# A change to a kernel

A Trainium2 kernel in raw Bass. Each change is traced through the code before it is run; then its result is given, and at the end why.

## The inputs

From the reference program:

~~~python
kernel_name = 'mk_prb_d2_jaxref_r8_a19ec6'
~~~

The reference program's inputs, by name, type and shape:

~~~text
L0_attn_qz: float32 [8, 512, 128]
L0_attn_ternary_factor_u: float32 [1024, 128]
L0_attn_ternary_factor_v: float32 [1024, 128]
L0_ffn_Wr: float32 [8, 128]
L0_ffn_Wqkv: float32 [8, 128, 384]
L0_ffn_Wo: float32 [8, 128, 128]
L1_attn_Wq: float32 [128, 64]
L1_attn_Wk: float32 [128, 64]
L1_attn_Wv: float32 [128, 64]
L1_attn_Wo: float32 [64, 128]
L1_attn_UL0: float32 [4, 4]
L1_attn_UL1: float32 [8, 8]
L1_attn_UL2: float32 [16, 8]
L1_attn_UL3: float32 [32, 8]
L1_attn_VR0: float32 [4, 4]
L1_attn_VR1: float32 [8, 8]
L1_attn_VR2: float32 [16, 8]
L1_attn_VR3: float32 [32, 8]
L1_attn_UR0: float32 [4, 4]
L1_attn_UR1: float32 [8, 8]
L1_attn_UR2: float32 [16, 8]
L1_attn_UR3: float32 [32, 8]
L1_attn_VL0: float32 [4, 4]
L1_attn_VL1: float32 [8, 8]
L1_attn_VL2: float32 [16, 8]
L1_attn_VL3: float32 [32, 8]
L1_ffn_w_gate: int32 [384, 128]
L1_ffn_w_up: int32 [384, 128]
L1_ffn_w_down: int32 [128, 384]
~~~

## The kernel

This version passes the check below. Parts that the changes do not touch are left out, as marked.

~~~python
from contextlib import ExitStack
import concourse.bass as bass
import numpy as np
from concourse import mybir
F32 = mybir.dt.float32
F32R = mybir.dt.float32r
I32 = mybir.dt.int32
ALU = mybir.AluOpType
ACT = mybir.ActivationFunctionType
AX = mybir.AxisListType
P = 128
B, T, D = 8, 512, 128
TB = T // P
EPS = 1e-5
C, R = 16, 64
PAIRS = C // 2
FACTOR_SCALE = 0.03125
E, KSEL = 8, 64
NROT = 64
EW = 3 * P + 2 * NROT + P
MASKED = -3.0e38
NPICK = 2 + 2 * E
DH, LEAF = 64, 4
LEVELS = [(4, 4, 8), (8, 8, 4), (16, 8, 2), (32, 8, 1)]
NF = 7
ROUNDS = 6
HIDDEN = 384
# ... lines 28 to 30 left out
F_BANKS = 4
# ... lines 32 to 45 left out
    return sum((kind in BY_ACT) == own for kind, _ in L1_STEPS[:STEP_AT[step] + 1])
X_PARTS = 4
X_PART = B // X_PARTS
# ... lines 49 to 53 left out
assert sum(L1_IN_HALF) == NL
PREP_IN_HALF = [("pu", "pv", "pj"), ("tu", "tv")]
PREP_K = {"pu": 1, "pv": 2, "tu": 3, "tv": 4}
# ... lines 57 to 63 stand in the diff
        steps, preps = steps[1:], preps[1:]
    if h == L1_AT["norm", 0]:
        work = [w for w in work if w[0] != "norm"] + [("norm", 0)]
    return work
# ... lines 68 to 71 left out
Y_AT = [L1_AT[("C", 1) if r == 0 else ("D", r + 1)] + 1 for r in range(ROUNDS)]
MIDDLE = [middle_of(h) for h in range(HALVES)]
X_BANKS = 3
X_ORDER = []
for _h in range(HALVES):
    X_ORDER += MIDDLE[_h] + [("y", r) for r in range(ROUNDS) if Y_AT[r] == _h]
while len(X_ORDER) % X_BANKS:
# ... lines 79 to 85 stand in the diff
        user = X_ORDER[(n - back) % len(X_ORDER)]
        if user[0] != "none" and among(user):
            return user, back > n
    assert False, work
def prep_index(g, k):
    return k - 1 if isinstance(g, int) and g < 0 else g * 4 + 3 + k
def build(nc, io):
    ctx = ExitStack()
    with ctx:
        def sb(name, shape, dt=F32):
            return ctx.enter_context(nc.sbuf_tensor(name, shape, dt))
        def sem(name):
            return ctx.enter_context(nc.semaphore(name))
        psum = ctx.enter_context(nc.psum_tensor("psum", [P, 8, 512], F32))
        bank = [psum[:, n] for n in range(8)]
        f_bank = bank[0:F_BANKS]
        o_bank = bank[4]
        x_banks = bank[5:8]
        last_banks, last_y_bank = [bank[6]] + bank[0:6], bank[7]
        def x_bank(work):
            return x_banks[X_AT[work] % X_BANKS]
        x_all = sb("x_all", [P, B, TB, D])
        xn1T = sb("xn1T", [P, B + 1, T])
        ident = sb("ident", [P, P])
        ones = sb("ones", [P, 512])
        kqv_hl = sb("kqv_hl", [P, 2, 2 * P], F32R)
        wo2 = sb("wo2", [P, D])
        top_w, bot_w = sb("top_w", [P, ROUNDS, DH]), sb("bot_w", [P, ROUNDS, DH])
        zsel = sb("zsel", [P, 1])
        wd = sb("wd", [P, HC, D])
        NA, NB_, ND = NF * P, NF * P, (NF - 2) * P
        e_str = sb("e_str", [P, NA + NB_ + ND], F32R)
# ... lines 118 to 124 stand in the diff
        mv1, ve1, rstd1 = sb("mv1", [P, B, TB, 2]), sb("ve1", [P, B, TB]), sb("rstd1", [P, B, TB])
        powc = sb("powc", [P, 1])
        sel_r = sb("sel_r", [P, TB, E * KSEL], F32R)
        idle = sb("idle", [P, 1])
        xn_s = sb("xn_s", [P, TB, D])
        sums = sb("sums", [P, 2, 2])
        small = sb("small", [P, 8])
        def view(a, shape):
            if len(shape) == 2:
                return a.rearrange("p (a b) -> p a b", a=shape[0])
# ... lines 135 to 142 stand in the diff
        u_w, v_w = sb_early("u_w", [P, PAIRS * D]), sb_early("v_w", [P, PAIRS * D])
        uT_w, vT_w = sb_early("uT_w", [P, C * R]), sb_early("vT_w", [P, C * R])
        wg, wu = sb_early("wg", [P, HIDDEN]), sb_early("wu", [P, HIDDEN])
        upper = sb_early("upper", [P, UPPER])
        picked_hl = sb_early("picked_parts", [P, 2, 2, T], F32R)
        at, at_upper = [0], [0]
        def take(*shape):
            n = int(np.prod(shape))
            at[0] += n
            assert at[0] <= ARENA, at[0]
            return view(arena[:, at[0] - n:at[0]], shape)
        def take_upper(*shape):
            n = int(np.prod(shape))
            at_upper[0] += n
            assert at_upper[0] <= UPPER, at_upper[0]
# ... lines 158 to 172 stand in the diff
        t2q, t2k = take_upper(T), take_upper(T)
        qf, kf = take_upper(T), take_upper(T)
        v_s, s1, ptT, avT = (take_upper(TB, P) for _ in range(4))
        y_s = take_upper(2, TB, P)
        nmax, rsum, rinv = take_upper(TB), take_upper(TB), take_upper(TB)
        at_upper[0] = mark
        wr_w = take_upper(E)
        wr_b = take_upper(B * (E * B + 1))
# ... lines 181 to 188 stand in the diff
        values_hl = [picked_hl[:, 1, par, 0:TB * NPICK].rearrange("p (k c) -> p k c", k=TB) for par in range(2)]
        tk_val, tk_work, tk_mask, tk_pos, tk_rank = (xgT[0:E * B, e].rearrange("p b k -> p (b k)") for e in range(5))
        tk_m8 = small[0:E * B, 0:8]
        at[0] = 2 * E * B * KSEL
        e_raw = take(NA + NB_ + ND)
        wi = take(3 * HIDDEN).bitcast(I32)
        kqv_raw = take(2 * P)
        at[0] = 0
        u_raw, v_raw = take(T), take(T)
        u_tok, v_tok = take(2, TB, P), take(2, TB, P)
        th_first = [take(4, T), take(4, T)]
        gT = take(T)
# ... lines 201 to 206 stand in the diff
        w_hl = [sb(n, [P, 2, PAIRS * D], F32R) for n in ("u_w_hl", "v_w_hl")]
        uv_hl = [sb(n, [P, 2, C * R], F32R) for n in ("uT_hl", "vT_hl")]
        gu_hl = [sb(n, [P, 2, HIDDEN], F32R) for n in ("gate_hl", "up_hl")]
        th_second = sb("th_second", [P, 4, T])
        def th_of(un):
            half, blk = un // TB, un % TB
            tiles = th_first[half % 2] if blk < 2 else th_second
            return tiles[:, blk % 2 * 2:blk % 2 * 2 + 2]
        xn1_hl, xn2_hl = sel_r[:, 0:2], sel_r[:, 2:4]
        s_stage, s_const = sem("stage_loaded"), sem("consts_loaded")
        s_x = [sem(f"x_part{n}_loaded") for n in range(X_PARTS)]
        s_first = sem("first_consts_loaded")
        s_hi, s_parts = sem("weights_high"), sem("weight_parts_ready")
        s_x1, s_x2 = sem("xn1_parts_ready"), sem("xn2_parts_ready")
        s_prep_w, s_ones, s_powc = sem("weights_split"), sem("ones_set"), sem("powc_set")
        s_stats, s_rstd = sem("stats_ready"), sem("rstd_ready")
        s_xn, s_xT, s_xnT = sem("xn_ready"), sem("xn_transposed"), sem("xn1T_ready")
        s_wr, s_lg = sem("router_weights_spread"), sem("logits_done")
        s_ex, s_tk, s_tkT, s_rv = sem("router_exp"), sem("topk_done"), sem("topk_transposed"), sem("ranks_ready")
        s_sel, s_gath, s_gx = sem("sel_ready"), sem("gathered"), sem("gather_copied")
        s_we, s_wo = [sem("expert_w0"), sem("expert_w1")], [sem("expert_wo0"), sem("expert_wo1")]
        s_q3, s_rope, s_vd, s_vs = sem("qkr_done"), sem("rope_done"), sem("expert_v_done"), sem("expert_v_copied")
        s_sc, s_sm, s_pexp, s_pt, s_ptc = (sem(n) for n in ("scores_done", "shifted", "probs_ready", "probsT_done", "probsT_copied"))
        s_av, s_avc, s_yd, s_ys = (sem(n) for n in ("av_done", "av_copied", "expert_y_done", "expert_y_scaled"))
# ... lines 231 to 237 stand in the diff
        s_us, s_vs_rdy = sem("u_parts_ready"), sem("v_parts_ready")
        s_f, s_th, s_out, s_oe = sem("scores_full"), sem("tanh_done"), sem("unit_done"), sem("o_evacuated")
        s_oh = sem("o_high_ready")
        s_lf, s_la, s_ld = sem("l1_bank_full"), sem("l1_emptied_by_act"), sem("l1_emptied_by_dve")
        def wait_emptied(engine, step, L):
            if step[0] in BY_ACT:
                engine.wait_ge(s_la, L * N_ACT + emptied_before(step))
            else:
                engine.wait_ge(s_ld, (L + 1) * N_DVE + emptied_before(step))
        s_stats2, s_rstd2, s_xn2 = sem("l1_stats"), sem("l1_rstd"), sem("l1_xn")
        s_min, s_exp, s_stk, s_tanh = sem("l1_min"), sem("l1_exp"), sem("l1_stack"), sem("l1_tanh")
        s_y, s_yadd, s_ysb = sem("l1_y"), sem("l1_y_added"), sem("l1_y_copied")
        s_st = sem("stored")
# ... lines 251 to 260 left out
        def pairs(fori, body, tail=0):
            for n in range(2):
                body(n, n)
            fori(1, (B - tail) // 2, lambda m: [body(m * 2 + par, par) for par in range(2)])
            for n in range(B - tail, B):
                body(n, n % 2)
        def lagged(fori, first, second):
# ... lines 268 to 275 left out
            second(B - 1, 1)
        def fori_of(engine):
            def fori(lo, hi, body):
                with engine.Fori(lo, hi) as m:
                    body(m)
            return fori
        def later(n):
# ... lines 283 to 288 stand in the diff
            for h in range(X_PARTS):
                part = slice(h * X_PART, (h + 1) * X_PART)
                sp.dma_start(x_all[:, part], io["x"][part].rearrange("b (k p) d -> p b k d", p=P)).then_inc(s_x[h], 16)
                if h == 0:
                    for dst, src in first_consts:
                        sp.dma_start(dst[:], src).then_inc(s_first, 16)
            for dst, src in consts + phase_consts:
                sp.dma_start(dst[:], src).then_inc(s_const, 16)
            for par in range(2):
                sp.dma_start(we[:, par], io["we"][par, :, 0:EW - P]).then_inc(s_we[par], 16)
                sp.dma_start(wo_e[:, par], io["we"][par, :, EW - P:EW]).then_inc(s_wo[par], 16)
            def load_qkv(n, par):
                sp.wait_ge(s_vd, n + 1)
                sp.dma_start(we[:, par], io["we"][n + 2, :, 0:EW - P]).then_inc(s_we[par], 16)
            def load_wo(n, par):
                sp.wait_ge(s_yd, n + 1)
                sp.dma_start(wo_e[:, par], io["we"][n + 2, :, EW - P:EW]).then_inc(s_wo[par], 16)
            sp.wait_ge(s_prep_w, 1)
# ... lines 307 to 313 stand in the diff
            with sp.Fori(0, E // 2 - 2) as m:
                for par in range(2):
                    n = m * 2 + par
                    load_wo(n, par)
                    move_rows(n, m, par)
                    load_qkv(n + 2, par)
            for par in range(2):
                load_wo(E - 4 + par, par)
# ... lines 322 to 330 stand in the diff
            pool.memset(powc[:], -0.5).then_inc(s_powc, 1)
            pool.memset(ones[:], 1.0).then_inc(s_ones, 1)
            pool.memset(xn1T[:, B, :], 0.0).then_inc(s_ones, 1)
            pool.wait_ge(s_powc, 1)
            for h in range(X_PARTS):
                part = slice(h * X_PART, (h + 1) * X_PART)
                pool.wait_ge(s_stats, h + 1)
                pool.tensor_tensor(rstd1[:, part], ve1[:, part], powc[:].unsqueeze(2).broadcast_to([P, X_PART, TB]), ALU.pow)\
# ... lines 339 to 345 left out
            pool.tensor_copy(e_str[:], e_raw[:]).then_inc(s_hi, 1)
            pool.wait_ge(s_hi, 1)
# ... lines 348 to 350 left out
            pool.tensor_scalar(wd[:], wi_v[:, 2].rearrange("p (h d) -> p h d", h=HC), W_SCALE, None, ALU.mult).then_inc(s_hi, 1)
            pool.wait_ge(s_hi, 2)
            pool.tensor_copy(e_swp[64:128, :], e_raw[64:128, :]).then_inc(s_hi, 1)
            pool.wait_ge(s_hi, 3)
            pool.tensor_tensor(e_swp[0:64, :], e_raw[0:64, :], e_str[0:64, :], ALU.subtract).then_inc(s_hi, 1)
            pool.wait_ge(s_hi, 4)
            for lo, n in ((2 * P, NA), (NA + 2 * P, NA + NB_), (NA + NB_, NA + NB_ + ND)):
                ins = pool.tensor_tensor(e_str[64:128, lo:n], e_raw[64:128, lo:n], e_str[64:128, lo:n], ALU.subtract)
# ... lines 359 to 378 stand in the diff
        @block.vector
        def _(dve):
            chain = [0, 0]
            def link(ins):
                ins.then_inc(s_chain, 1)
                chain[1] += 1
                dve.wait_ge(s_chain, chain[0] + chain[1])
            def carry():
                nc.vector.memset(idle[:], 0.0)
            def loop(lo, hi, links, body):
                first = chain[0] + chain[1]
                with dve.Fori(lo, hi) as n:
                    chain[0], chain[1] = (n - lo if lo else n) * links + first, 0
                    body(n)
                    assert chain[1] == links, chain
                chain[0], chain[1] = first + (hi - lo) * links, 0
# ... lines 395 to 412 left out
            def part_statistics(h):
                part = slice(h * X_PART, (h + 1) * X_PART)
# ... lines 415 to 423 left out
                nc.vector.tensor_scalar(ve1[:, part], mv1[:, part, :, 1], EPS, None, ALU.add).then_inc(s_stats, 1)
            def part_rows(h):
                dve.wait_ge(s_rstd, h + 1)
                for n in range(h * X_PART, (h + 1) * X_PART):
                    if n >= 2:
                        dve.wait_ge(s_xT, n - 1)
                    normalised(xn_g[:, n % 2], n, mv1[:, n, :, 0:1], rstd1[:, n].unsqueeze(2)).then_inc(s_xn, 1)
# ... lines 431 to 435 left out
            nc.vector.tensor_copy(wr_b.rearrange("p (b s) -> p b s", b=B)[:, :, 0:E * B:B],
                                  wr_w.unsqueeze(1).broadcast_to([P, B, E])).then_inc(s_wr, 1)
# ... lines 438 to 448 left out
            for n in range(2):
                dve.wait_ge(s_xT, B - 1 + n)
                normalised(xn_g[:, n], n, mv1[:, n, :, 0:1], rstd1[:, n].unsqueeze(2)).then_inc(s_xg, 1)
# ... lines 452 to 460 left out
            nc.vector.tensor_tensor(tk_rank, tk_pos, tk_mask, ALU.mult).then_inc(s_tk, 1)
            rank_of, value_of = (rvT[:, a].rearrange("p k (e b) -> p k e b", e=E) for a in range(2))
            dve.wait_ge(s_rv, 1)
            def gather(n, par):
# ... lines 465 to 474 left out
                for k in range(TB):
                    ins = nc.vector.tensor_tensor(sels[par][:, k].rearrange("p (e q) -> p e q", e=E),
                                                  rk_s[:, par, k].unsqueeze(2).broadcast_to([P, E, KSEL]),
                                                  iota1.unsqueeze(1).broadcast_to([P, E, KSEL]), ALU.is_equal)
                dve.wait_ge(s_xgh, n + 1)
                nc.vector.tensor_tensor(xn_hl[:, par, 1], xn, xn_hl[:, par, 0], ALU.subtract).then_inc(s_sel, 1)
            gather(0, 0)
# ... lines 482 to 487 stand in the diff
                    dve.wait_ge(s_ymv[par], m * 32)
                nc.vector.tensor_tensor(y_s[:, par], bank[7][:].rearrange("p (a m) -> p a m", a=TB),
                                        rinv.unsqueeze(2).broadcast_to([P, TB, P]), ALU.mult).then_inc(s_ys, 1)
            def expert(n, par, m):
# ... lines 492 to 503 left out
                nc.vector.tensor_tensor(kf[0:64], kf[0:64], t2k[0:64], ALU.add).then_inc(s_rope, 1)
# ... lines 505 to 512 left out
                nc.vector.tensor_scalar(nmax[:], nmax[:], -1.0, None, ALU.mult).then_inc(s_sm, 1)
# ... lines 514 to 521 left out
            dve.wait_ge(s_ys, E - 1)
# ... lines 523 to 527 left out
            def prep_u(g, q, par):
                dve.wait_ge(s_prep_free, prep_index(g, 1) + 1)
                if q is not None:
                    dve.wait_ge(s_f, (q - 1) * 16)
                split(u_raw, u_hl, par).then_inc(s_us, 1)
            def prep_v(g, par):
                dve.wait_ge(s_prep_free, prep_index(g, 2) + 1)
                split(v_raw, v_hl, par).then_inc(s_vs_rdy, 1)
# ... lines 536 to 551 stand in the diff
                  .then_inc(s_oe, 1)
            def add_y(r, L):
                bk = x_bank(("y", r))
                dve.wait_ge(s_y, L * ROUNDS + r + 1)
# ... lines 556 to 561 left out
            def split2(src, stk):
                link(nc.vector.tensor_copy(stk[:], src[:]))
                nc.vector.tensor_tensor(stk[64:128], src[64:128], stk[64:128], ALU.subtract).then_inc(s_stk, 1)
            def l1_statistics(L):
                wait_emptied(dve, ("back", 0), L)
                link(variances(L, mv_s))
                nc.vector.tensor_scalar(ve[:], mv_s[:, :, 1], EPS, None, ALU.add).then_inc(s_stats2, 1)
            def l1_rows(L):
                dve.wait_ge(s_rstd2, L + 1)
                normalised(xn_s, L, mv_s[:, :, 0:1], rstd_s[:].unsqueeze(2)).then_inc(s_xn2, 1)
            def l1(step, L, bk):
                kind, f = step
                s = L * NL + STEP_AT[step]
                if kind == "back":
                    dve.wait_ge(s_lf, s + 1)
                    nc.vector.tensor_tensor(x_all[:, L], bk[:].rearrange("p (k d) -> p k d", k=TB), x_all[:, L],
                                            ALU.add).then_inc(s_ld, 1)
                elif kind == "kq":
                    wait_emptied(dve, ("norm", 0), L)
                    nc.vector.tensor_tensor(xn2_hl[:, 1], xn2T[:], xn2_hl[:, 0], ALU.subtract).then_inc(s_x2, 1)
# ... lines 582 to 584 left out
                    nc.vector.scalar_tensor_tensor(kf32[:], bk[:], 0.0, kexp[:], ALU.max, ALU.add).then_inc(s_ld, 1)
# ... lines 586 to 588 left out
                    nc.vector.tensor_tensor(k_stk[64:128], kf32[0:64], k_stk[0:64], ALU.subtract).then_inc(s_stk, 1)
                    nc.vector.tensor_tensor(q_stk[0:64], kf32[64:128], q_stk[64:128], ALU.subtract).then_inc(s_stk, 1)
# ... lines 591 to 593 left out
                elif kind == "A":
                    dve.wait_ge(s_lf, s + 1)
                    wait_emptied(dve, ("B", f), L)
                    nc.vector.tensor_tensor(ab[:], bk[:], (bs6 if f == NF - 1 else bs)[:], ALU.mult).then_inc(s_ld, 1)
                    wait_emptied(dve, step, L)
                    link(nc.vector.tensor_tensor_scan(pre[:], ones[:], ab[:], 0.0, ALU.mult, ALU.add))
                elif kind in "CD":
                    r, half = round_of(kind, f)
# ... lines 602 to 604 left out
                    nc.vector.tensor_tensor(pc[half][:, r % 2], bk[:], pre[:], ALU.mult).then_inc(s_ld, 1)
# ... lines 606 to 616 left out
                elif kind == "gate":
# ... lines 618 to 620 left out
                    nc.vector.scalar_tensor_tensor(gated[:], tg[:], 1.0, bk[:], ALU.add, ALU.mult).then_inc(s_ld, 1)
                elif kind == "up":
# ... lines 623 to 625 left out
                    nc.vector.scalar_tensor_tensor(hid[f], gated[:], 0.5, bk[:], ALU.mult, ALU.mult).then_inc(s_ld, 1)
                elif kind == "down":
                    dve.wait_ge(s_lf, s + 1)
                    wait_emptied(dve, ("yo", 0), L)
                    nc.vector.tensor_tensor(x_all[:, L], bk[:].rearrange("p (k d) -> p k d", k=TB), x_all[:, L],
                                            ALU.add).then_inc(s_ld, 1)
# ... lines 632 to 671 stand in the diff
                    for step in L1_STEPS:
                        l1(step, i - 1, last_banks[STEP_AT[step] % len(last_banks)])
                        if step == ("back", 0):
                            l1_statistics(i - 1)
                            l1_rows(i - 1)
                    return
                for h in range(HALVES):
# ... lines 679 to 686 stand in the diff
                        elif work[0] == "pj":
                            if some_before:
                                add_g(i, j)
                        elif not is_prep(work) and second:
                            l1(work, i - 1, x_bank(work))
# ... lines 692 to 694 left out
                    if second and h == L1_AT["back", 0]:
# ... lines 696 to 698 left out
                    for r in range(ROUNDS):
                        if second and Y_AT[r] == h:
                            add_y(r, i - 1)
# ... lines 702 to 708 stand in the diff
            def copy(dst, src):
                return nc.scalar.activation(dst, src, ACT.Copy)
            def transposed(n, par):
                act.wait_ge(s_xT, n + 1)
                copy(xn1T[:, n], bank[par][:]).then_inc(s_xnT, 1)
            pairs(fori_of(act), transposed)
            act.wait_ge(s_lg, 1)
            nc.scalar.activation(tk_work, bank[2][0:E * B], ACT.Exp, scale=-1.0).then_inc(s_ex, 1)
            act.wait_ge(s_tkT, 1)
            copy(rvT[:].rearrange("p a k c -> p (a k c)"), bank[2][:]).then_inc(s_rv, 1)
            def picked(n, par):
# ... lines 720 to 722 left out
                copy(picks[:, n], bank[4 + par][:, 0:(E // 2) * NPICK]).then_inc(s_gx, 1)
# ... lines 724 to 729 left out
            def attended(n, first):
# ... lines 731 to 733 left out
                copy(ptT[:].rearrange("p a m -> p (a m)"), bank[5][:]).then_inc(s_ptc, 1)
# ... lines 735 to 737 left out
                copy(avT[:].rearrange("p a m -> p (a m)"), bank[6][:]).then_inc(s_avc, 1)
            def expert(n, par):
# ... lines 740 to 744 left out
                copy(kf[64:128], bank[1][64:128]).then_inc(s_qk_hi, 1)
# ... lines 746 to 748 left out
                copy(v_s[:].rearrange("p a m -> p (a m)"), bank[3][:]).then_inc(s_vs, 1)
# ... lines 750 to 759 left out
            def prep_raw(g, k, raw, total, par, q, bk):
                act.wait_ge(s_prep_full, prep_index(g, k) + 1)
                if not (isinstance(g, int) and g < 0):
                    act.wait_ge(s_us if k == 1 else s_vs_rdy, g + 1)
                    act.wait_ge(s_prep_full, prep_index(g, 1))
                if q is not None:
                    act.wait_ge(s_oe, (q - 1) * 2)
                nc.scalar.activation(raw[:], bk[:], ACT.Copy, accum_out=total[:, par:par + 1]).then_inc(s_prep_free, 1)
            def prep_tok(g, k, tok, par, q, bk):
                act.wait_ge(s_prep_full, prep_index(g, k) + 1)
                if q is not None:
                    act.wait_ge(s_out, (q - 1) * 8)
                copy(tok[:, par].rearrange("p k c -> p (k c)"), bk[:]).then_inc(s_prep_free, 1)
            def tanh_unit(i, un):
                at = 2 * un % F_BANKS
# ... lines 775 to 778 left out
                nc.scalar.activation(th_of(un), psum[:, at:at + 2], ACT.Tanh, scale=0.5 * FACTOR_SCALE ** 2).then_inc(s_th, 2)
            def l1(step, L, bk):
# ... lines 781 to 789 left out
                elif kind == "v":
                    act.wait_ge(s_lf, s + 1)
                    act.wait_ge(s_stk, L * 3 + 2)
                    copy(kf32[:], bk[:]).then_inc(s_la, 1)
                elif kind == "B":
# ... lines 795 to 797 left out
                    if f == NF - 1:
# ... lines 799 to 801 left out
                elif kind == "gate":
                    act.wait_ge(s_lf, s + 1)
                    if f:
# ... lines 805 to 814 stand in the diff
                        l1(step, i - 1, last_banks[STEP_AT[step] % len(last_banks)])
                        if step == ("up", 0):
                            act.wait_ge(s_y, i * ROUNDS)
                            copy(y_sb[:], last_y_bank[:]).then_inc(s_ysb, 1)
                    return
                for h in range(HALVES):
# ... lines 821 to 825 left out
                    for work in MIDDLE[h]:
                        if work[0] == "pu":
                            prep_raw(g, 1, u_raw, sums[:, 1], (j + 1) % 2, q, x_bank(work))
                        elif work[0] == "pv":
                            prep_raw(g, 2, v_raw, sums[:, 0], (j + 1) % 2, q, x_bank(work))
                        elif work[0] == "tu":
# ... lines 832 to 838 stand in the diff
                            tanh_unit(i + 1, ahead - PAIRS * UNITS)
                        else:
                            tanh_unit(i, ahead)
# ... lines 842 to 844 left out
            with act.Fori(1, B) as i:
# ... lines 846 to 848 left out
        def _(pe):
            def mm(out, lhsT, rhs, start=True, stop=True):
                return nc.tensor.matmul(out, lhsT, rhs, start=start, stop=stop)
# ... lines 852 to 906 left out
            def expert_out(n, par, m, first):
                pe.wait_ge(s_avc, n + 1)
                pe.wait_ge(s_wo[par], m * 16 + 16)
                if not first:
                    pe.wait_ge(s_ys, n)
# ... lines 912 to 914 left out
            def expert(n, par, m):
# ... lines 916 to 922 left out
                mm(bank[2][:], w[:, 2 * P:3 * P], xg).then_inc(s_q3, 1)
                mm(bank[0][:], w[:, 0:P], xg).then_inc(s_q3, 1)
                mm(bank[1][:], w[:, P:2 * P], xg).then_inc(s_q3, 1)
# ... lines 926 to 951 left out
            def product(bk, w_parts, cols, x_parts):
                mm(bk[:], w_parts[:, 0, cols], x_parts[:, 0], True, False)
                mm(bk[:], w_parts[:, 0, cols], x_parts[:, 1], False, False)
                return mm(bk[:], w_parts[:, 1, cols], x_parts[:, 0], False, True)
            def wait_bank(work, i, second):
                def emptied(user, i):
                    kind, n = user
# ... lines 959 to 964 stand in the diff
                        pe.wait_ge(s_yadd, (i - 1) * ROUNDS + n + 1)
                    else:
                        wait_emptied(pe, user, i - 1)
                user, in_batch_before = bank_user_before(work, lambda w: second or is_prep(w) and w != ("pj", 0))
                if not second and in_batch_before:
                    return
                emptied(user, i - 1 if in_batch_before else i)
                if in_batch_before and not is_prep(user):
                    user, _ = bank_user_before(work, is_prep)
                    emptied(user, i - 1)
            def prep(g, k, j, batch, bk):
                pair = slice(j * P, (j + 1) * P)
                if k in (1, 2) and isinstance(g, int) and g < 0:
                    ins = mm(bk[:], (uT_w if k == 1 else vT_w)[:, pair], xn1T[:, 0])
# ... lines 979 to 984 stand in the diff
                    for t in range(TB):
                        ins = nc.tensor.transpose(bk[:, t * P:(t + 1) * P], (u_raw if k == 3 else v_raw)[:, t * P:(t + 1) * P],
                                                  ident[:])
                ins.then_inc(s_prep_full, 1)
            def project(g, j, bk):
                pe.wait_ge(s_oe, g * 2)
                was = (j - 1) % PAIRS
                passes = [(o, a, b) for o in range(2) for a, b in ((0, 0), (0, 1), (1, 0))]
# ... lines 993 to 998 stand in the diff
                if u == 0:
                    pe.wait_ge(s_us, i * PAIRS + j + 1)
                    pe.wait_ge(s_vs_rdy, i * PAIRS + j + 1)
                if not (isinstance(i, int) and i == 0 and 2 * un < F_BANKS):
                    pe.wait_ge(s_th, i * 128 + 2 * un + 2 - F_BANKS)
                cols = slice(blk * P, (blk + 1) * P)
                kept, sent = (v_hl, u_hl) if o == 0 else (u_hl, v_hl)
                for a, b in ((0, 0), (0, 1), (1, 0)):
                    for h in range(2):
                        rows = slice(64 * h, 64 * h + 64)
# ... lines 1009 to 1011 left out
            def weighted(i, un, first_batch):
# ... lines 1013 to 1015 left out
                if u == 0:
                    pe.wait_ge(s_prep_free, 4 if first_batch and j == 0 else prep_index(g - 1, 4) + 1)
# ... lines 1018 to 1021 left out
                for h in range(2):
                    rows = slice(64 * h, 64 * h + 64)
# ... lines 1024 to 1032 left out
            def y_round(r, L, bk, first, last):
                wait_emptied(pe, ("C", 1) if r == 0 else ("D", r + 1), L)
                mm(bk[0:64], top_w[:, r], pc[0][:, r % 2], first, last)
                mm(bk[64:128], bot_w[:, r], pc[1][:, r % 2], first, last).then_inc(s_y, 1)
            def l1(step, L, bk):
# ... lines 1038 to 1046 left out
                if kind == "back":
                    pe.wait_ge(s_pj_free, (L + 1) * PAIRS)
# ... lines 1049 to 1060 left out
                elif kind == "yo":
                    for t in range(TB):
                        ins = mm(bk[:, t * P:(t + 1) * P], y_sb[:, t * P:(t + 1) * P], wo2[:])
                elif kind in ("gate", "up"):
                    ins = product(bk, gu_hl[kind == "up"], slice(f * P, (f + 1) * P), xn2_hl)
                elif kind == "down":
                    for t in range(TB):
                        for h in range(HC):
# ... lines 1069 to 1090 stand in the diff
                L = i - 1
                if not attn:
                    wait_bank(("pj", 0), i, second)
                    project(i * PAIRS, 0, x_bank(("pj", 0)))
                    pe.wait_ge(s_prep_free, i * PAIRS * 4 + 4)
# ... lines 1096 to 1107 left out
                for h in range(HALVES):
                    j = h // 2
                    g = i * PAIRS + j
                    scores(i, h * TB + 2)
# ... lines 1112 to 1118 stand in the diff
                        elif is_prep(work):
                            wait_bank(work, i, second)
                            prep(g, PREP_K[kind], (j + 1) % PAIRS, i if j < PAIRS - 1 else i + 1, x_bank(work))
                        elif second:
                            wait_bank(work, i, second)
# ... lines 1124 to 1126 left out
                    for ahead in range(h * TB + 4, h * TB + 6):
                        if h == HALVES - 1:
                            scores(i + 1, ahead - PAIRS * UNITS)
                        else:
                            scores(i, ahead)
                    for un in range(h * TB, h * TB + TB):
                        weighted(i, un, not second)
                    for r in range(ROUNDS):
# ... lines 1135 to 1141 stand in the diff
            scores(0, 1)
            iteration(0, True, False)
            with pe.Fori(1, B) as i:
                iteration(i, True, True)
            iteration(B, False, True)
def tables():
    half = NROT // 2
# ... lines 1149 to 1151 left out
    at = np.arange(P)
    same = at[:, None] // KSEL == at[None, :] // KSEL
    seen = same & (at[:, None] >= at[None, :])
    return {
# ... lines 1156 to 1158 left out
        "tokens": np.tile(np.arange(T, dtype=np.float32), (P, 1)),
# ... lines 1160 to 1163 left out
def laid_out(x):
# ... lines 1165 to 1168 left out
    we = np.concatenate([wq, wk, wq[:, :, turned], wk[:, :, turned], wv, wo], axis=2)
# ... lines 1170 to 1218 left out
~~~

## The check

Each version is built for the chip and then run in the instruction-level simulator with its race detector on. The run must end, and the outputs must be finite and agree with the reference within bounds. A version can fail by a data race, a semaphore race, a deadlock, NaN or inf, wrong values, a read of memory that it has not written, or a refusal by the build. The simulator fills memory that was never written with NaN and refuses most reads of bytes that still belong to an earlier tile.

## Change 1, to the kernel above

~~~diff
--- before.py
+++ after.py
@@ -57,7 +57,7 @@
 def middle_of(h):
     at = sum(L1_IN_HALF[:h])
     steps = L1_STEPS[at:at + L1_IN_HALF[h]]
-    preps = [(kind, h // 2) for kind in PREP_IN_HALF[h % 2]]
+    preps = [(kind, h // 2) for kind in PREP_IN_HALF[h % 2]] + [("sc", 0)] * (h == 1)
     work = []
     while steps or preps:
         work += steps[:1] + preps[:1]
@@ -79,7 +79,7 @@
     X_ORDER.append(("none", 0))
 X_AT = {w: n for n, w in enumerate(X_ORDER) if w[0] != "none"}
 def is_prep(work):
-    return work[0] in ("pu", "pv", "pj", "tu", "tv")
+    return work[0] in ("pu", "pv", "pj", "tu", "tv", "sc")
 def bank_user_before(work, among):
     n = X_AT[work]
     for back in range(X_BANKS, len(X_ORDER) + 1, X_BANKS):
@@ -118,7 +118,7 @@
         e_swp = sb("e_swp", [P, NA + NB_ + ND], F32R)
         E_AT = {"A": 0, "B": NA, "C": NA, "D": NA + NB_ - 2 * P}
         u_hl, v_hl = (sb(n, [P, 2, 2, T], F32R) for n in ("u_parts", "v_parts"))
-        k_stk, q_stk, vl_stk = (sb(n, [P, T], F32R) for n in ("k_stk", "q_stk", "vl_stk"))
+        k_stk, q_stk, vl_stk, selT_last = (sb(n, [P, T], F32R) for n in ("k_stk", "q_stk", "vl_stk", "selT_last"))
         stats = sb("stats", [P, TB, 6])
         mv_s, rstd_s, ve = sb("mv_s", [P, TB, 2]), sb("rstd_s", [P, TB]), sb("ve", [P, TB])
         mr_s = sb("mr_s", [P, 2, 2, TB])
@@ -135,8 +135,11 @@
             if len(shape) == 3:
                 return a.rearrange("p (a b c) -> p a b c", a=shape[0], b=shape[1])
             return a
-        ARENA, UPPER = 14848, 6924
+        ARENA, UPPER = 14400, 6924
         arena = sb("arena", [P, ARENA])
+        KEPT = ARENA - T - 2 * B * (E // 2)
+        tokens = arena[:, ARENA - T:ARENA]
+        pick_at, pick_value = (view(arena[:, lo:lo + B * (E // 2)], (B, E // 2)) for lo in (KEPT, KEPT + B * (E // 2)))
         early = ExitStack()
         def sb_early(name, shape, dt=F32):
             return early.enter_context(nc.sbuf_tensor(name, shape, dt))
@@ -158,15 +161,14 @@
             return view(upper[:, at_upper[0] - n:at_upper[0]], shape)
         xgT = take(E, B, KSEL)
         csg = take(E, B, KSEL)
-        y_all = take(B, E // 2, D)
+        at[0] += 2 * E * B * KSEL // 2
         rvT = take(2, TB, E * B)
         rk_s = take(2, TB, E)
         iota1 = take(KSEL)
-        tokens = take(T)
         picks = take(B, (E // 2) * NPICK)
-        iv_s = take(2, 2, E // 2)
         token_at = take(TB)
         causal = take(P)
+        assert at[0] <= KEPT
         we, wo_e = take_upper(2, EW - P), take(2, P)
         mark = at_upper[0]
         xg_s = take_upper(T)
@@ -181,8 +183,6 @@
         xn_g = take_upper(2, TB, D)
         stats1 = take_upper(B, TB, 6)
         table = take_upper(TB, P)
-        at[0] = E * B * KSEL
-        selT = take(2, E // 2, T)
         sels = [sel_r, v_hl[:].rearrange("p a b t -> p (a b) t")]
         xn_hl = u_hl
         table_hl = picked_hl[:, 0]
@@ -201,6 +201,10 @@
         xn2T, kmin, kexp, kf32, bs, bs6, ab, pre = (take(T) for _ in range(8))
         y_sb, gated, tg = kmin, ab, kexp
         pc = [take(2, T), take(2, T)]
+        y_rows, y_weighted = xn_s, kf32.rearrange("p (e d) -> p e d", e=E // 2)
+        y_hl = [k_stk, q_stk]
+        selT = [sel_r[:, 2], sel_r[:, 3], vl_stk[:], selT_last[:]]
+        assert at[0] <= KEPT
         hid = [pc[0][:, 0], pc[1][:, 0], pc[1][:, 1]]
         early.close()
         o_hl = sb("o_hl", [P, 2, 2, T], F32R)
@@ -231,7 +235,7 @@
         s_ymv = [sem("expert_y_moved0"), sem("expert_y_moved1")]
         s_xg, s_xgh = sem("gather_rows_ready"), sem("gather_rows_high_ready")
         s_qk_hi, s_xgs = sem("qk_passed_rows"), sem("picked_copied")
-        s_selw, s_scat, s_ffn = (sem(n) for n in ("selT_ready", "scattered", "ffn_added"))
+        s_yl, s_yp, s_scat, s_scf = (sem(n) for n in ("expert_rows_loaded", "expert_rows_split", "scattered", "scatter_copied"))
         s_chain = sem("dve_chain")
         s_prep_full, s_prep_free = sem("prep_bank_full"), sem("prep_bank_free")
         s_pj_full, s_pj_free = sem("projected"), sem("projection_added")
@@ -283,6 +287,7 @@
             return not (isinstance(n, int) and n < 2)
         def after_first(n):
             return not (isinstance(n, int) and n < 1)
+        y_dram = nc.dram_tensor("expert_rows", (B, E, KSEL, D), F32)
         block = ctx.enter_context(nc.Block())
         @block.sync
         def _(sp):
@@ -307,7 +312,7 @@
             def move_rows(n, ep, par):
                 sp.wait_ge(s_ys, n + 1)
                 for half in range(2):
-                    sp.dma_start(y_all[64 * par:64 * par + 64].rearrange("p (q r) e d -> p q r e d", r=2)[:, :, half, ep, :],
+                    sp.dma_start(y_dram.ap().rearrange("(a r) (e h) q d -> r h e q a d", r=2, h=2)[half, par, ep],
                                  y_s[64 * half:64 * half + 64, par]).then_inc(s_ymv[par], 16)
             load_qkv(0, 0)
             load_qkv(1, 1)
@@ -322,9 +327,23 @@
                 move_rows(E - 4 + par, E // 2 - 2, par)
             for par in range(2):
                 move_rows(E - 2 + par, E // 2 - 1, par)
-            with sp.Fori(0, B) as n:
+            def load_rows(n):
+                sp.dma_start(y_rows[:], y_dram.ap()[n].rearrange("(e h) q d -> (h q) e d", h=2)).then_inc(s_yl, 16)
+            def store(n):
                 wait_emptied(sp, ("down", 0), n)
                 sp.dma_start(io["out"][n].rearrange("(k p) d -> p k d", p=P), x_all[:, n]).then_inc(s_st, 16)
+            for par in range(2):
+                sp.wait_ge(s_ymv[par], 16 * E)
+            load_rows(0)
+            sp.wait_ge(s_yp, 1)
+            load_rows(1)
+            with sp.Fori(1, B - 1) as n:
+                sp.wait_ge(s_yp, n + 1)
+                wait_emptied(sp, ("norm", 0), n - 1)
+                load_rows(n + 1)
+                store(n - 1)
+            store(B - 2)
+            store(B - 1)
             sp.wait_ge(s_st, 16 * B)
         @block.gpsimd
         def _(pool):
@@ -359,20 +378,17 @@
             ins.then_inc(s_prep_w, 1)
             pool.wait_ge(s_ymv[0], 16 * E)
             pool.wait_ge(s_ymv[1], 16 * E)
-            first = ((uT_w, uv_hl[0]), (vT_w, uv_hl[1]), (wg, gu_hl[0]), (wu, gu_hl[1]))
-            then = ((u_w, w_hl[0]), (v_w, w_hl[1]))
-            for w, parts in first:
-                pool.tensor_copy(parts[:, 0], w[:]).then_inc(s_hi, 1)
-            pool.wait_ge(s_hi, 4 + len(first))
-            for w, parts in first:
-                pool.tensor_tensor(parts[:, 1], w[:], parts[:, 0], ALU.subtract).then_inc(s_parts, 1)
-            pool.wait_ge(s_parts, len(first))
+            def split_weights(pairs, done):
+                for w, parts in pairs:
+                    pool.tensor_copy(parts[:, 0], w[:]).then_inc(s_hi, 1)
+                pool.wait_ge(s_hi, 4 + done + len(pairs))
+                for w, parts in pairs:
+                    pool.tensor_tensor(parts[:, 1], w[:], parts[:, 0], ALU.subtract).then_inc(s_parts, 1)
+            split_weights(((uT_w, uv_hl[0]), (vT_w, uv_hl[1])), 0)
+            split_weights(((wg, gu_hl[0]), (wu, gu_hl[1])), 2)
+            pool.wait_ge(s_parts, 4)
             pool.wait_ge(s_prep_full, 2)
-            for w, parts in then:
-                pool.tensor_copy(parts[:, 0], w[:]).then_inc(s_hi, 1)
-            pool.wait_ge(s_hi, 4 + len(first) + len(then))
-            for w, parts in then:
-                pool.tensor_tensor(parts[:, 1], w[:], parts[:, 0], ALU.subtract).then_inc(s_parts, 1)
+            split_weights(((u_w, w_hl[0]), (v_w, w_hl[1])), 4)
             with pool.Fori(0, B) as n:
                 pool.wait_ge(s_stats2, n + 1)
                 pool.tensor_tensor(rstd_s[:], ve[:], powc[:].broadcast_to([P, TB]), ALU.pow).then_inc(s_rstd2, 1)
@@ -482,6 +498,11 @@
             gather(1, 1)
             loop(1, B // 2, 2, lambda m: [gather(m * 2 + par, par) for par in range(2)])
             dve.wait_ge(s_gx, B)
+            nc.vector.tensor_copy(pick_at[:], picks.rearrange("p b (e s) -> p b e s", s=NPICK)[:, :, :, 0])
+            for h in range(2):
+                rows = slice(64 * h, 64 * h + 64)
+                high, low = (picks[rows, :, base:base + (E // 2 - 1) * (NPICK + 2) + 1:NPICK + 2] for base in (2 + h, 2 + E + h))
+                nc.vector.tensor_tensor(pick_value[rows], high, low, ALU.add)
             def expert_rows(n, par, m):
                 dve.wait_ge(s_yd, n + 1)
                 if after_first(m):
@@ -536,16 +557,14 @@
             def add_g(i, j):
                 bk = x_bank(("pj", j))
                 dve.wait_ge(s_pj_full, i * PAIRS + j)
-                if j == 1:
-                    ins = nc.vector.tensor_scalar(gT[:], bk[:], 0.5 * FACTOR_SCALE ** 2, None, ALU.mult)
-                else:
-                    ins = nc.vector.scalar_tensor_tensor(gT[:], bk[:], 0.5 * FACTOR_SCALE ** 2, gT[:], ALU.mult, ALU.add)
-                ins.then_inc(s_pj_free, 1)
+                nc.vector.scalar_tensor_tensor(gT[:], bk[:], 0.5 * FACTOR_SCALE ** 2, gT[:], ALU.mult, ALU.add).then_inc(s_pj_free, 1)
             def evac_o(g, j, o, some_before):
                 total = sums[:, o, j % 2:j % 2 + 1]
                 dve.wait_ge(s_out, g * 8 + 4 * (o + 1))
                 if some_before:
                     dve.wait_ge(s_pj_full, g)
+                elif o == 0:
+                    dve.wait_ge(s_parts, 6)
                 nc.vector.tensor_scalar(o_hl[:, o, 0], o_bank[:], total, None, ALU.add).then_inc(s_oh, 1)
                 dve.wait_ge(s_oh, g * 2 + o + 1)
                 nc.vector.scalar_tensor_tensor(o_hl[:, o, 1], o_bank[:], total, o_hl[:, o, 0], ALU.add, ALU.subtract)\
@@ -632,40 +651,21 @@
             def split_rows(batch):
                 link(nc.vector.tensor_copy(xn1_hl[:, 0], xn1T[:, batch]))
                 nc.vector.tensor_tensor(xn1_hl[:, 1], xn1T[:, batch], xn1_hl[:, 0], ALU.subtract).then_inc(s_x1, 1)
-            def weights_back(n, par):
-                mine = picks[:, n].rearrange("p (c s) -> p c s", s=NPICK)
-                if later(n):
-                    dve.wait_ge(s_scat, n - 1)
-                nc.vector.tensor_copy(iv_s[:, par, 0], mine[:, :, 0])
-                for h in range(2):
-                    rows = slice(64 * h, 64 * h + 64)
-                    high, low = (picks[rows, n, base:base + (E // 2 - 1) * (NPICK + 2) + 1:NPICK + 2] for base in (2 + h, 2 + E + h))
-                    ins = nc.vector.tensor_tensor(iv_s[rows, par, 1], high, low, ALU.add)
-                link(ins)
+            def scatter_operands(i):
+                dve.wait_ge(s_yl, i * 16 + 16)
+                link(nc.vector.tensor_tensor(y_weighted, y_rows[:], pick_value[:, i].unsqueeze(2).broadcast_to([P, E // 2, D]), ALU.mult))
+                link(nc.vector.tensor_copy(y_hl[0][:], kf32[:]))
                 for e2 in range(E // 2):
-                    ins = nc.vector.tensor_scalar(selT[:, par, e2], tokens[:], iv_s[:, par, 0, e2:e2 + 1], iv_s[:, par, 1, e2:e2 + 1],
-                                                  ALU.is_equal, ALU.mult)
-                ins.then_inc(s_selw, 1)
-            def add_experts(n, par):
-                dve.wait_ge(s_scat, n + 1)
-                nc.vector.tensor_tensor(x_all[:, n], bank[par][:].rearrange("p (k d) -> p k d", k=TB), x_all[:, n],
-                                        ALU.add).then_inc(s_ffn, 1)
-            weights_back(0, 0)
-            weights_back(1, 1)
+                    nc.vector.tensor_scalar(selT[e2], tokens[:], pick_at[:, i, e2:e2 + 1], None, ALU.is_equal)
+                nc.vector.tensor_tensor(y_hl[1][:], kf32[:], y_hl[0][:], ALU.subtract).then_inc(s_yp, 1)
+            def start_g(i):
+                dve.wait_ge(s_scat, i + 1)
+                nc.vector.tensor_copy(gT[:], x_bank(("sc", 0))[:]).then_inc(s_scf, 1)
             prep_u(-1, None, 0)
             prep_v(-1, 0)
             split_rows(0)
-            def add_and_weights(n, par):
-                add_experts(n, par)
-                weights_back(n + 2, par)
-            add_and_weights(0, 0)
-            add_and_weights(1, 1)
-            loop(1, B // 2 - 1, 2, lambda m: [add_and_weights(m * 2 + par, par) for par in range(2)])
-            add_experts(B - 2, 0)
-            add_experts(B - 1, 1)
-            dve.wait_ge(s_ffn, B)
+            dve.wait_ge(s_prep_w, 1)
             nc.vector.memset(bs6[64:128], 1.0)
-            dve.wait_ge(s_parts, 6)
             def iteration(i, attn, second):
                 if not attn:
                     add_g(i, 0)
@@ -679,8 +679,12 @@
                     j, o = h // 2, h % 2
                     g = i * PAIRS + j
                     some_before = second or j
+                    if h == 0:
+                        scatter_operands(i)
                     for work in MIDDLE[h]:
-                        if work[0] == "pu":
+                        if work[0] == "sc":
+                            start_g(i)
+                        elif work[0] == "pu":
                             prep_u(g, g + 1 if some_before else None, (j + 1) % 2)
                         elif work[0] == "pv":
                             prep_v(g, (j + 1) % 2)
@@ -702,7 +706,7 @@
             iteration(0, True, False)
             def body(i):
                 iteration(i, True, True)
-            loop(1, B, 2 * PAIRS + 1 + 2 + 2 + NF + 1, body)
+            loop(1, B, 2 * PAIRS + 1 + 2 + 2 + NF + 1 + 2, body)
             iteration(B, False, True)
         @block.scalar
         def _(act):
@@ -805,10 +809,9 @@
                         wait_emptied(act, ("gate", f - 1), L)
                     nc.scalar.activation(tg[:], bk[:], ACT.Tanh, scale=0.5).then_inc(s_tanh, 1)
             prep_raw(-1, 1, u_raw, sums[:, 1], 0, None, x_banks[0])
-            prep_raw(-1, 2, v_raw, sums[:, 0], 0, None, x_banks[0])
-            prep_tok(-1, 3, u_tok, 0, None, x_banks[0])
+            prep_raw(-1, 2, v_raw, sums[:, 0], 0, None, x_banks[1])
+            prep_tok(-1, 3, u_tok, 0, None, x_banks[2])
             prep_tok(-1, 4, v_tok, 0, None, x_banks[0])
-            act.wait_ge(s_ffn, B)
             def iteration(i, attn, second):
                 if not attn:
                     for step in L1_STEPS:
@@ -832,7 +835,7 @@
                             prep_tok(g, 3, u_tok, (j + 1) % 2, q, x_bank(work))
                         elif work[0] == "tv":
                             prep_tok(g, 4, v_tok, (j + 1) % 2, q, x_bank(work))
-                        elif work[0] != "pj" and second:
+                        elif not is_prep(work) and second:
                             l1(work, i - 1, x_bank(work))
                     for ahead in range(h * TB + 4, h * TB + 6):
                         if h == HALVES - 1:
@@ -959,6 +962,8 @@
                     g = i * PAIRS + n
                     if kind == "pj":
                         pe.wait_ge(s_pj_free, g)
+                    elif kind == "sc":
+                        pe.wait_ge(s_scf, i + 1)
                     elif is_prep(user):
                         pe.wait_ge(s_prep_free, prep_index(g, PREP_K[kind]) + 1)
                     elif kind == "y":
@@ -979,6 +984,8 @@
                 elif k in (1, 2):
                     if j == 0 and k == 1:
                         pe.wait_ge(s_x1, batch + 1)
+                    if isinstance(g, int) and g == 0 and k == 1:
+                        pe.wait_ge(s_parts, 2)
                     ins = product(bk, uv_hl[k - 1], pair, xn1_hl)
                 else:
                     pe.wait_ge(s_prep_free, prep_index(g, k - 2) + 1)
@@ -993,6 +1000,12 @@
                 for n, (o, a, b) in enumerate(passes):
                     ins = mm(bk[:], w_hl[o][:, a, was * D:(was + 1) * D], o_hl[:, o, b], n == 0, n == len(passes) - 1)
                 ins.then_inc(s_pj_full, 1)
+            def scatter(i, bk):
+                pe.wait_ge(s_yp, i + 1)
+                for e2 in range(E // 2):
+                    for part in range(2):
+                        ins = mm(bk[:], y_hl[part][:, e2 * D:(e2 + 1) * D], selT[e2], e2 == part == 0, e2 == E // 2 - 1 and part == 1)
+                ins.then_inc(s_scat, 1)
             def scores(i, un):
                 j, u = un // UNITS, un % UNITS
                 par, o, blk = j % 2, u // TB, u % TB
@@ -1069,22 +1082,9 @@
                             ins = mm(bk[:, t * P:(t + 1) * P], hid[h][:, t * P:(t + 1) * P], wd[:, h], h == 0, h == HC - 1)
                 ins.then_inc(s_lf, 1)
             for k in range(1, 5):
-                if k > 1:
-                    pe.wait_ge(s_prep_free, k - 1)
-                prep(-1, k, 0, 0, x_banks[0])
-            pe.wait_ge(s_ymv[0], 16 * E)
-            pe.wait_ge(s_ymv[1], 16 * E)
-            def scatter(n, par):
-                pe.wait_ge(s_selw, n + 1)
-                if later(n):
-                    pe.wait_ge(s_ffn, n - 1)
-                for k in range(TB):
-                    for e2 in range(E // 2):
-                        ins = mm(bank[par][:, k * P:(k + 1) * P], selT[:, par, e2, k * P:(k + 1) * P], y_all[:, n, e2],
-                                 e2 == 0, e2 == E // 2 - 1)
-                ins.then_inc(s_scat, 1)
-            pairs(fori_of(pe), scatter)
-            pe.wait_ge(s_ffn, B)
+                if k == 4:
+                    pe.wait_ge(s_prep_free, 1)
+                prep(-1, k, 0, 0, x_banks[(k - 1) % X_BANKS])
             pe.wait_ge(s_prep_w, 1)
             pe.wait_ge(s_ones, 2)
             def iteration(i, attn, second):
@@ -1112,7 +1112,12 @@
                     scores(i, h * TB + 3)
                     for work in MIDDLE[h]:
                         kind = work[0]
-                        if kind == "pj":
+                        if kind == "sc":
+                            wait_bank(work, i, second)
+                            scatter(i, x_bank(work))
+                        elif kind == "pj":
+                            if isinstance(i, int) and i == 0 and j == 1:
+                                pe.wait_ge(s_parts, 6)
                             if second or j:
                                 wait_bank(work, i, second)
                                 project(g, j, x_bank(work))
@@ -1135,7 +1140,6 @@
                         if second and Y_AT[r] == h:
                             wait_bank(("y", r), i, second)
                             y_round(r, L, x_bank(("y", r)), True, True)
-            pe.wait_ge(s_parts, 6)
             pe.wait_ge(s_x1, 1)
             pe.wait_ge(s_prep_free, 4)
             scores(0, 0)
~~~

### Trace

1. Hunks in order, no judgement.
- `middle_of(1)` gains `("sc", 0)`, and `is_prep` learns "sc". `X_ORDER` and the bank numbers of `bank[5:8]` shift.
- A new SBUF tensor `selT_last` is added.
- `ARENA` goes from 14848 to 14400. `KEPT`, `tokens`, `pick_at` and `pick_value` sit at fixed offsets at its end.
- The first phase loses `y_all`, `tokens` and `iv_s`. A hole of 4096 columns replaces `y_all`, and an assert follows `causal`.
- The second phase aliases `y_rows` on `xn_s`, `y_weighted` on `kf32`, `y_hl` on `k_stk` and `q_stk`, and `selT` on `sel_r[:, 2:4]`, `vl_stk` and `selT_last`.
- Semaphores: `s_selw` and `s_ffn` go; `s_yl`, `s_yp` and `s_scf` come.
- DRAM tensor `y_dram`: `move_rows` writes it, `load_rows` reads it.
- Pool weight splits are regrouped.
- DVE gains the pick prologue, `scatter_operands` and `start_g`, and `add_g` always accumulates.
- ACT and PE: the early preps use three banks, and the old scatter and its waits go.

2. `gT`. `start_g(i)` copies the scatter bank into `gT`; `add_g(i, j)` then adds pairs j = 1 to 7, and `add_g(i+1, 0)` adds the last. Would `start_g(i)` overwrite batch i-1 before "back" has read it? "sc" joins half 1, after `add_g(i, 0)` of half 0. The half that holds "back" depends on `L1_IN_HALF`, which is left out. If "back" is in half 1, it comes first there, and DVE waits on `s_lf` for it before "sc". The printed lines cannot go further.

3. Scatter algebra. `mm(bk, y_hl[part][:, e2*D:...], selT[e2])` has lhsT [128 picks, 128 features] and rhs [128, 512], so out is [features, tokens], the layout of `gT`. `start` holds only at e2 = 0, part = 0, and stop at e2 = 3, part = 1. The 512 fp32 columns fill one PSUM bank. The weight now multiplies y, and `is_equal` alone makes the selection, so the sum is unchanged.

4. Row loads. `load_rows(0)` waits for both `s_ymv` at 128, which is 4 experts × 2 DMAs × 16. `load_rows(1)` waits `s_yp >= 1`. In the loop n runs 1 to 6: `s_yp >= n+1` and "norm" of L = n-1 come first, so `xn_s` has been read by the scatter and by the transpose before it is refilled. At n = 6, `load_rows(7)` goes out; then store(5), store(6), store(7). DVE waits for `i*16 + 16`, and only one load is in flight at a time. This is sound, and no cycle appears, since store(n-1) needs only iteration n.

5. Chain count. `scatter_operands` has two `link` calls and the constant gained `+ 2`. The removed `weights_back` loop had its own count. Consistent.

6. `wait_bank` for "sc". `start_g(i)` raises `s_scf` to i+1, and `emptied` waits for `i + 1` with i already lowered when the user is a batch back. Consistent.

7. Early preps. k = 1 to 4 go to banks 5, 6, 7 and 5. k = 4 waits `s_prep_free >= 1` for bank 5. Bank 7 held the expert output, which DVE reads in `expert_rows` with `s_ys`. The printed waits before `prep(-1, 3)` on bank 7 are only `s_prep_free >= 1`, an ACT event. The removed `s_ymv` waits came after the preps anyway, but the preps then used only bank 5. Is DVE's read for expert 7 ordered before this write? No printed line does it: `expert_out(7)` waits only `s_ys >= 7`. The end of PE's expert phase is left out, so this stays a likely hazard, not a proved one.

8. Arena, second phase: 512·2 + 1024·2 = 3072; `th_first` 4096 gives 7168; `gT` gives 7680; eight T tiles give 11776; `pc` 2048 gives 13824. `KEPT` = 14400 - 512 - 64 = 13824. The assert holds exactly.

9. Arena, first phase: `xgT` 4096, `csg` 8192, the hole 12288, `rvT` 12800, `rk_s` 12864, `iota1` 12928, `picks` (8·4·18 = 576) 13504, `token_at` 13508, `causal` 13636. The assert `at[0] <= KEPT` holds here. The next line is `we, wo_e = take_upper(2, EW - P), take(2, P)`, and its second part is an arena `take` of 256: columns 13636 to 13892. `take` itself asserts only against 14400. So `wo_e` runs 68 columns past `KEPT`.

10. What lies there? `wo_e[:, 1]` is columns 13764 to 13892. `pick_at` is 13824 to 13856, `pick_value` 13856 to 13888, and `tokens` begins at 13888. Columns 60 to 127 of expert 1's output weight share bytes with all of `pick_at` and `pick_value`, and with `tokens[0:4]`.

11. Who touches them, and in what order? SP issues `sp.dma_start(wo_e[:, par], ...).then_inc(s_wo[par], 16)` at the start. The printed wait on `s_wo` is PE's in `expert_out`. DVE waits `s_gx >= B` and then writes `pick_at` and `pick_value`; no printed wait ties that write to `s_wo[1]`. `expert_out(1)` waits for `s_wo[1]` later, and only on PE. So a DMA write and a DVE write of the same bytes are unordered. The `tokens` load, whose list is left out, would also meet the `wo_e[:, 1]` load. The Trainium skill's page on DMA states that two DMAs through the same engine are not ordered and that only the completion semaphore orders them.

12. Values, if the race were passed over: the pick writes replace weight columns of expert 1, then `load_wo` for experts 3, 5 and 7 replaces the picks with weights. `selT` would match nearly nothing and the pick weights would be nonsense. The output would be wrong on any schedule.

13. Other accesses in brief. `k_stk`, `q_stk`, `vl_stk` and `sel_r[:, 2:4]` are rewritten in half 0 of iteration i, after DVE has waited for PE's L = i-2 results, so that reuse looks ordered. `y_hl` and `selT` are F32R on both matmul sides.

14. Weighing. The overlap of `wo_e[:, 1]` with the kept picks is certain from the printed takes, and the first conflicting pair is unordered writes during the loads and the pick prologue, ahead of any output comparison. Bank 7 is a second possible race. Wrong values would follow only if the detector passed both. The forecast is a data race.

Verdict before the run: it fails with a data race (chance of passing: 4 in 100).

### Result

The version failed with a data race.

~~~text
RaceCondition: Single-core race (core 0)
WRITE(arena) without proper synchronization with prior op WRITE(arena) that updates consts_loaded to 192, but this WRITE only waited on consts_loaded >= 0. Both are SDMA packets (numbered per (queue, engine) ring, over the whole run, in the order their producers registered them): prior is packets on HWDGE queue of SP (qSPDynamicHW) engines 0,1,2,3,4,5,6,7,8,9,10,11,12,13,14,15 (#17 on engine 0); current is packets on HWDGE queue of SP (qSPDynamicHW) engines 0,1,2,3,4,5,6,7,8,9,10,11,12,13,14,15 (#22 on engine 0): same ring (engine 0), but no packet from #17 up to (not including) #22 carries DM [cut]
Prior Instruction I-69 :  SP DMACopy out=[dt.float32@arena_set+13888:[[14400, 128], [1, 512]]] in=[dt.float32@in_tokens_set:[[512, 128], [1, 512]]] queue=qSPDynamicHW mode=Copy oob_is_err=True cce_op=AluOpType.bypass single_packet=False ant_dge_precooked=True  update:S[consts_loaded]+=16
Current Instruction I-74 :  SP DMACopy out=[dt.float32@arena_set+13764:[[14400, 128], [1, 128]]] in=[dt.float32@in_we_set+82432:[[640, 128], [1, 128]]] queue=qSPDynamicHW mode=Copy oob_is_err=True cce_op=AluOpType.bypass single_packet=False ant_dge_precooked=True  update:S[expert_wo1]+=16
~~~

## Trying a fix

Steps 9 to 11 hold: I-69 loads `tokens` at 13888, and I-74 loads `wo_e[:, 1]` at 13764 to 13892; the message is cut. Columns 12032 to 12288 of the hole, after `kqv_raw`, are free for `wo_e`. Step 7's likely bank 7 race needs `s_ys`.

~~~diff
--- before.py
+++ after.py
@@ -162,5 +162,6 @@
         xgT = take(E, B, KSEL)
         csg = take(E, B, KSEL)
-        at[0] += 2 * E * B * KSEL // 2
+        at[0] += 2 * E * B * KSEL // 2 - 2 * P
+        wo_e = take(2, P)
         rvT = take(2, TB, E * B)
         rk_s = take(2, TB, E)
@@ -170,5 +171,5 @@
         causal = take(P)
         assert at[0] <= KEPT
-        we, wo_e = take_upper(2, EW - P), take(2, P)
+        we = take_upper(2, EW - P)
         mark = at_upper[0]
         xg_s = take_upper(T)
@@ -1083,4 +1084,6 @@
                 ins.then_inc(s_lf, 1)
             for k in range(1, 5):
+                if k == 3:
+                    pe.wait_ge(s_ys, E)
                 if k == 4:
                     pe.wait_ge(s_prep_free, 1)
~~~

`e_raw`, `wi` and `kqv_raw` end at 8192 + 3840 = 12032, so the 256 columns of `wo_e` fit exactly and `causal` still ends at 13636, below `KEPT`. `pc[0]` reuses those bytes only after expert 7. `E` is the last count of `s_ys`, and its final increment needs no prep, so no deadlock is expected. Left-out L1 placement leaves risk for `gT` and `sel_r`; a pass is likelier than not. Chance of passing: 74 in 100.

The patched version passed the check.

The run confirms that moving `wo_e` cures the overlap; the patched version was not run on a chip. The `s_ys` wait was not tested alone; PE's third prep can no longer overlap DVE's last read of `bank[7]`. That its last increment needs no prep rests on left-out DVE lines. An assert after `kqv_raw = take(2 * P)` would guard the new slot, which nothing bounds from below.

## Why change 1 failed

The deciding rule, from the Trainium skill's DMA page, is that neither a shared queue nor a shared engine orders two DMA writes; a completion semaphore does, and SP waits on none between these loads. Before the change `tokens` and `wo_e` came from one cursor, so they were disjoint.

A chip would be harmed: whichever load lands last, the picks and expert weights still share bytes (not run).

The trace in hindsight. The forecast was right, by the true cause. Steps 9 to 11 decided it, and they hold. The message settles the doubt in step 11: `tokens`, whose list is left out, is loaded on SP's queue before `wo_e[:, 1]`.

Step 2 rested on the left-out `L1_IN_HALF`, and step 7 on PE lines left out; both said so, and step 7 stayed a suspicion. The patched version waits with `pe.wait_ge(s_ys, E)` before the third prep writes `bank[7]`, which orders that write after DVE's read.

To carry over. When buffers move from a bump allocator to fixed offsets at the arena's end, check every `take` whose buffer is in use at the same time against the new boundary, not only those before the assert.
